# Modulated self-attention, then a two-layer windowed-attention transformer, with gated residuals

A Trainium2 kernel in raw Bass, and a series of changes to it. Each change is traced through the code, then its result is given.

The kernel runs five phases in turn: preparation, attention, its finish, a two-layer transformer and the output. Preparation projects the tokens, and Scalar, Vector and Pool split the queries and keys into bf16 parts that Sync saves to DRAM. Attention runs over batches and head groups: Vector takes row maxima, Pool's `negative_parts` splits their negatives into three bf16 parts, and Scalar applies the exponential. The transformer phase calls one slot function per compute engine through `iterate`, eight slots a pass, with passes 0, 1, `B` and `2 * B` unrolled and the others in `Fori` loops. Counted semaphores order the steps across engines, and `loaded` and `cleared` hold the transformer back until its constants and set-up writes are in place.

## The inputs

The reference program's inputs, by name, type and shape:

~~~text
L0_attn_x: float32 [4, 1024, 128]
L0_attn_Wq: float32 [128, 128]
L0_attn_bq: float32 [128]
L0_attn_Wk: float32 [128, 128]
L0_attn_bk: float32 [128]
L0_attn_Wv: float32 [128, 128]
L0_attn_bv: float32 [128]
L0_attn_Wo: float32 [128, 128]
L0_attn_bo: float32 [128]
L0_ffn_wqkv: float32 [2, 128, 1536]
L0_ffn_q_scale: float32 [2, 64]
L0_ffn_k_scale: float32 [2, 64]
L0_ffn_wo: float32 [2, 512, 128]
L0_ffn_ln_g: float32 [2, 128]
L0_ffn_ln_b: float32 [2, 128]
L0_ffn_w1: float32 [2, 128, 682]
L0_ffn_b1: float32 [2, 682]
L0_ffn_w2: float32 [2, 341, 128]
L0_ffn_b2: float32 [2, 128]
L0_c: float32 [4, 128]
L0_wmod: float32 [128, 768]
~~~

## The kernel

This version passes the check below. Parts that the changes do not touch are left out, as marked.

~~~python
from contextlib import ExitStack
import numpy as np
import concourse.bass as bass
from concourse import mybir
F32 = mybir.dt.float32
BF16 = mybir.dt.bfloat16
ALU = mybir.AluOpType
ACT = mybir.ActivationFunctionType
AX = mybir.AxisListType
P = 128
B, N, D = 4, 1024, 128
H, HD = 16, 8
TOK = B * N
CH = 512
NCH = TOK // CH
TPC = CH // P
TPB = N // P
GH = 4
NG = H // GH
PAIRS = H // 2
QROWS = (0, 1, 2, 0, 1, 0)
KROWS = (0, 0, 0, 1, 1, 2)
SROWS = HD * len(QROWS)
MROWS = 3
PROWS = 2 * SROWS
STACK = PROWS + 2 * MROWS
VW = 2 * HD
ATT_SCALE = float(1.0 / np.sqrt(np.float32(HD)))
EPS = 1e-5
SAVE_INC = 16 * 2 * len(QROWS)
FILL_INC = 16 * 4
# ... lines 32 to 39 left out
def prep_phase(nc, t, dram):
    with ExitStack() as ctx:
        def sb(name, shape, dt=F32):
            return ctx.enter_context(nc.sbuf_tensor(name, shape, dt))
        def sem(name):
            return ctx.enter_context(nc.semaphore(name))
# ... lines 46 to 59 left out
        banks = [ctx.enter_context(nc.psum_tensor(f"prep{i}", [P, CH], F32)) for i in range(7)]
# ... lines 61 to 84 left out
        low_ready = sem("low_ready")
        v_kept = sem("v_kept")
        block = ctx.enter_context(nc.Block())
        x_dram = dram["L0_attn_x"].rearrange("b (t p) d -> p (b t) d", p=P)
        consts = [
            (t["wmod"][:, :], dram["L0_wmod"]),
            (t["c_t"][:, :], dram["L0_c"].rearrange("b d -> d b")),
            (t["identity"][:, :], dram["identity"]),
            (t["center"][:, :], dram["center"]),
            (t["wq"][:, :], dram["L0_attn_Wq"]),
            (t["wk"][:, :], dram["L0_attn_Wk"]),
            (t["wv"][:, :], dram["L0_attn_Wv"]),
            (t["wo"][:, :], dram["L0_attn_Wo"]),
        ] + [(t["bias4"][:, i:i + 1], dram[f"L0_attn_{n}"].rearrange("(p a) -> p a", a=1))
             for i, n in enumerate(("bq", "bk", "bv", "bo"))]
        @block.sync
        def _(sp):
            for i in range(2):
                sp.dma_start(x_tok[:, i], x_dram[:, i * TPC:(i + 1) * TPC, :]).then_inc(x_loaded[i], 16)
            for dst, src in consts:
                sp.dma_start(dst, src, allow_slow_non_contiguous=True).then_inc(const_loaded, 16)
            def next_x(b):
                for i in range(2):
                    sp.wait_ge(x_turned, 2 * b + (i - 1))
                    sp.dma_start(x_tok[:, i], x_dram[:, bass.ds((2 * b + i) * TPC, TPC), :]
                                 ).then_inc(x_loaded[i], 16)
            def save_parts(b):
                sp.wait_ge(low_ready, 4 * b + 4)
                for w, rows in enumerate((QROWS, KROWS)):
                    for r, part in enumerate(rows):
                        sp.dma_start(t["part_rows"][w, :, r, :, bass.ds(b * N, N)],
                                     t["qk_parts"][:, w, part, bass.ds(b * N, N)]).then_inc(t["parts_saved"], 16)
            next_x(1)
            save_parts(0)
            sp.wait_ge(t["parts_saved"], SAVE_INC)
            sp.wait_ge(k_clear, 4)
            for j in range(NG):
                fill_stack(sp, t, 0, j)
            with sp.Fori(1, B - 1) as b:
                next_x(b + 1)
                save_parts(b)
            save_parts(B - 1)
        @block.gpsimd
        def _(pool):
            nc.gpsimd.memset(t["mean"][:, :], 1.0 / D).then_inc(gp, 1)
            nc.gpsimd.memset(t["v_slots"][:, :, :, :, HD:VW], 1.0).then_inc(gp, 1)
            nc.gpsimd.memset(t["eps_col"][:, :], EPS).then_inc(gp, 1)
            k_words = t["k_stack"][:, :, :].rearrange("p h n -> p (h n)").bitcast(mybir.dt.uint32)
            nc.gpsimd.memset(k_words, 0).then_inc(k_clear, 1)
            pool.wait_ge(k_clear, 1)
            nc.gpsimd.memset(t["k_stack"][PROWS:STACK, 1::2, :], 1.0).then_inc(k_clear, 1)
            pool.wait_ge(k_clear, 2)
            nc.gpsimd.memset(t["k_stack"][PROWS:PROWS + MROWS, 1::2, :], 0.0).then_inc(k_clear, 1)
            pool.wait_ge(k_clear, 3)
            nc.gpsimd.memset(t["k_stack"][PROWS:PROWS + MROWS, 0::2, :], 1.0).then_inc(k_clear, 1)
            pool.wait_ge(k_clear, 4)
            with pool.Fori(0, B) as b:
                for i in range(2):
                    for w in range(2):
                        where = bass.ds((2 * b + i) * CH, CH)
                        mid, low = t["qk_parts"][:, w, 1, where], t["qk_parts"][:, w, 2, where]
                        pool.wait_ge(rest_ready, 4 * b + (2 * i + w + 1))
                        nc.gpsimd.tensor_copy(mid, rest[:, i, w]).then_inc(mid_ready, 1)
                        pool.wait_ge(mid_ready, 4 * b + (2 * i + w + 1))
                        nc.gpsimd.tensor_tensor(low, rest[:, i, w], mid, ALU.subtract).then_inc(low_ready, 1)
        @block.scalar
        def _(act):
            act.wait_ge(const_loaded, 16 * len(consts))
            nc.scalar.activation(c_exp[:, :], t["c_t"][:, :], ACT.Exp, scale=-1.0).then_inc(c_exp_ready, 1)
            act.wait_ge(gp, 3)
            with act.Fori(0, B) as b:
                for i in range(2):
                    act.wait_ge(centred, 2 * b + (i + 1))
                    nc.scalar.activation(squares[:, i], bank_cv[i][:, :], ACT.Square).then_inc(squared, 1)
                for i in range(2):
                    act.wait_ge(var_ready, 2 * b + (i + 1))
                    nc.scalar.activation(log_var[:, i], bank_vk[i][:, :], ACT.Ln, bias=t["eps_col"][:, :]
                                         ).then_inc(log_ready, 1)
                    act.wait_ge(log_ready, 2 * b + (i + 1))
                    nc.scalar.activation(rstd[:, i], log_var[:, i], ACT.Exp, scale=-0.5).then_inc(rstd_ready, 1)
                for i in range(2):
                    for w, bank in enumerate((bank_xq[i], bank_vk[i])):
                        act.wait_ge(qk_ready, 4 * b + (2 * i + w + 1))
                        nc.scalar.activation(t["qk_parts"][:, w, 0, bass.ds((2 * b + i) * CH, CH)], bank[:, :],
                                             ACT.Identity, bias=t["bias4"][:, w:w + 1]).then_inc(high_ready, 1)
        @block.vector
        def _(dve):
            dve.wait_ge(c_exp_ready, 1)
            nc.vector.tensor_scalar(c_den[:, :], c_exp[:, :], 1.0, None, ALU.add).then_inc(silu_step, 1)
            dve.wait_ge(silu_step, 1)
            nc.vector.reciprocal(c_rec[:, :], c_den[:, :]).then_inc(silu_step, 1)
            dve.wait_ge(silu_step, 2)
            nc.vector.tensor_tensor(silu_c[:, :], t["c_t"][:, :], c_rec[:, :], ALU.mult).then_inc(silu_step, 1)
            nc.vector.tensor_copy(t["identity_bf"][:, :], t["identity"][:, :])
            dve.wait_ge(mod_ready, 1)
            mod = t["mod"]
            nc.vector.tensor_copy(mod[:, :, :], ps_mod[:, 0:6 * B].rearrange("p (s b) -> p s b", b=B)
                                  ).then_inc(mod_step, 1)
            nc.vector.tensor_tensor(t["wo_bv"][:, :], ps_mod[:, 6 * B:6 * B + 1], t["bias4"][:, 3:4], ALU.add
                                    ).then_inc(mod_step, 1)
            dve.wait_ge(mod_step, 2)
            for s in (1, 4):
                nc.vector.tensor_scalar(mod[:, s, :], mod[:, s, :], 1.0, None, ALU.add).then_inc(mod_step, 1)
            for n, s in enumerate((2, 5)):
                nc.vector.tensor_scalar(gate_sign[:, n], mod[:, s, :], 0.0, 2.0, ALU.is_ge, ALU.mult
                                        ).then_inc(mod_step, 1)
                nc.vector.tensor_scalar(gate_neg[:, n], mod[:, s, :], -1.0, 0.25, ALU.mult, ALU.max
                                        ).then_inc(mod_step, 1)
            dve.wait_ge(mod_step, 8)
# ... lines 194 to 196 left out
            for n, s in enumerate((2, 5)):
                nc.vector.scalar_tensor_tensor(out=mod[:, s, :], in0=gate_sign[:, n], scalar=-1.0,
                                               in1=gate_abs[:, n], op0=ALU.add, op1=ALU.mult).then_inc(mod_step, 1)
            dve.wait_ge(mod_step, 12)
            nc.vector.tensor_scalar(t["ga_bias"][:, :], mod[:, 2, :], t["wo_bv"][:, 0:1], None, ALU.mult
                                    ).then_inc(bias_ready, 1)
            with dve.Fori(0, B) as b:
                for i in range(2):
                    dve.wait_ge(x_turned, 2 * b + (i + 1))
                    nc.vector.tensor_copy(t["x_t"][:, bass.ds((2 * b + i) * CH, CH)], bank_xq[i][:, :]
                                          ).then_inc(x_kept, 1)
                for i in range(2):
# ... lines 209 to 212 left out
                    nc.vector.tensor_scalar(h_mod[:, i], normed[:, i], mod[:, 1, bass.ds(b, 1)],
                                            mod[:, 0, bass.ds(b, 1)], ALU.mult, ALU.add).then_inc(h_ready, 1)
                for i in range(2):
                    dve.wait_ge(v_ready, 2 * b + (i + 1))
                    nc.vector.tensor_copy(t["v_all"][:, bass.ds((2 * b + i) * TPC, TPC), :],
                                          bank_cv[i][:, :].rearrange("p (t f) -> p t f", t=TPC)).then_inc(v_kept, 1)
                    for w, bank in enumerate((bank_xq[i], bank_vk[i])):
                        dve.wait_ge(high_ready, 4 * b + (2 * i + w + 1))
                        nc.vector.scalar_tensor_tensor(out=rest[:, i, w], in0=bank[:, :],
                                                       scalar=t["bias4"][:, w:w + 1],
                                                       in1=t["qk_parts"][:, w, 0, bass.ds((2 * b + i) * CH, CH)],
                                                       op0=ALU.add, op1=ALU.subtract).then_inc(rest_ready, 1)
                dve.wait_ge(low_ready, 4 * b + 4)
        @block.tensor
# ... lines 227 to 263 left out
def attention_phase(nc, t, dram):
    KT = N // P
    QT = CH // P
    UNITS = 2 * KT * GH
    BLOCKS = 2 * KT
    POS = QT * GH + 1
    TURN = 2
    ROWS_INC = 16 * 2
    OUT_INC = 16
    with ExitStack() as ctx:
        def sb(name, shape, dt=F32):
            return ctx.enter_context(nc.sbuf_tensor(name, shape, dt))
        def sem(name):
            return ctx.enter_context(nc.semaphore(name))
        probs = sb("probs", [P, 2, GH, CH])
        row_max = sb("row_max", [P, 2, QT, GH])
        max_rest = sb("max_rest", [P, 2, QT, GH])
        zeros = sb("zeros", [P, QT, GH])
        max_parts = sb("max_parts", [P, 2, QT, GH, MROWS], BF16)
        max_rows = sb("max_rows", [GH * MROWS, 2, CH], BF16)
        head_out = sb("head_out", [P, 2, CH])
        ps_max = [ctx.enter_context(nc.psum_tensor(f"ps_max{i}", [P, N], F32)) for i in range(2)]
        ps_score = [ctx.enter_context(nc.psum_tensor(f"ps_score{i}", [P, CH], F32)) for i in range(2)]
        ps_out = [ctx.enter_context(nc.psum_tensor(f"ps_out{i}", [P, CH], F32)) for i in range(2)]
        stacked = t["stacked"]
        v_placed = [sem(f"v_placed{j}") for j in range(NG)]
        max_scores = sem("max_scores")
        max_taken = sem("max_taken")
        zeros_set = sem("zeros_set")
        part_step = sem("part_step")
        parts_ready = sem("parts_ready")
        rows_placed = [sem(f"rows_placed{c}") for c in range(2)]
        out_placed = [sem(f"out_placed{c}") for c in range(2)]
        probs_ready = sem("probs_ready")
        values_done = sem("values_done")
        out_kept = sem("out_kept")
        scores_ready = sem("scores_ready")
        block = ctx.enter_context(nc.Block())
# ... lines 302 to 308 left out
        def taken(g, p, first=False, last=False):
            if last:
                return 2 * POS * g
            return p + 1 if first and p < TURN else 2 * POS * g + p
        def rows_turned(g, c, last=False):
            return taken(g + 1, TURN, last=last) if c else taken(g, POS + TURN)
        @block.sync
        def _(sp):
# ... lines 317 to 327 left out
            def batch(b, last):
                for j in range(NG):
# ... lines 330 to 336 left out
                    if not last:
                        sp.wait_ge(scores_ready, UNITS * g + UNITS)
                        fill_stack(sp, t, b + 1, j)
            with sp.Fori(0, B - 1) as b:
                batch(b, False)
            batch(B - 1, True)
            for c in range(2):
                sp.wait_ge(out_placed[c], OUT_INC * NG * B + 1)
        @block.gpsimd
        def _(pool):
            def place_v(b, j):
                nc.gpsimd.tensor_copy(
                    t["v_slots"][:, j, :, :, 0:HD],
                    t["v_all"][:, bass.ds(b * TPB, TPB), GH * HD * j:GH * HD * (j + 1)]
                    .rearrange("p t (h d) -> p t h d", h=GH)).then_inc(v_placed[j], 1)
            def negative_parts(g, c, first=False):
                step = 4 * (2 * g + c)
                pool.wait_ge(max_taken, taken(g, POS * (c + 1) - 1, first))
                high, mid, low = (max_parts[:, c, :, :, k] for k in range(MROWS))
                nc.gpsimd.tensor_tensor(high, zeros[:, :, :], row_max[:, c], ALU.subtract).then_inc(part_step, 1)
                pool.wait_ge(part_step, step + 1)
                nc.gpsimd.tensor_tensor(max_rest[:, c], row_max[:, c], high, ALU.add).then_inc(part_step, 1)
                pool.wait_ge(part_step, step + 2)
                nc.gpsimd.tensor_tensor(mid, zeros[:, :, :], max_rest[:, c], ALU.subtract).then_inc(part_step, 1)
                pool.wait_ge(part_step, step + 3)
                nc.gpsimd.tensor_tensor(max_rest[:, c], max_rest[:, c], mid, ALU.add).then_inc(part_step, 1)
                pool.wait_ge(part_step, step + 4)
                nc.gpsimd.tensor_tensor(low, zeros[:, :, :], max_rest[:, c], ALU.subtract).then_inc(parts_ready, 1)
            nc.gpsimd.memset(zeros[:, :, :], 0.0).then_inc(zeros_set, 1)
            pool.wait_ge(zeros_set, 1)
            for j in range(NG):
                place_v(0, j)
            for c in range(2):
                negative_parts(0, c, True)
            def batch(b, last):
                for j in range(NG):
                    g = NG * b + j
                    if not (last and j == NG - 1):
                        for c in range(2):
                            negative_parts(g + 1, c)
                    if not last:
                        pool.wait_ge(values_done, BLOCKS * g + (BLOCKS + 2))
                        place_v(b + 1, j)
            with pool.Fori(0, B - 1) as b:
                batch(b, False)
            batch(B - 1, True)
        @block.scalar
        def _(act):
            act.sem_inc(values_done, 2)
            for c in range(2):
                act.sem_inc(out_placed[c], 1)
            def keep_out(g, c):
                act.wait_ge(values_done, BLOCKS * g + (KT * (c + 1) + 2))
                act.wait_ge(out_placed[c], OUT_INC * g + 1)
                nc.scalar.activation(head_out[:, c], ps_out[c][:, :], ACT.Copy).then_inc(out_kept, 1)
            def batch(b):
                for j in range(NG):
                    g = NG * b + j
                    for n in range(BLOCKS):
                        act.wait_ge(values_done, BLOCKS * g + (n + 1))
                        for h in range(GH):
                            u = GH * n + h
                            act.wait_ge(scores_ready, UNITS * g + (u + 1))
                            nc.scalar.activation(probs[:, n % 2, h], ps_score[u % 2][:, :], ACT.Exp,
                                                 scale=ATT_SCALE).then_inc(probs_ready, 1)
                        if n == KT:
                            keep_out(g, 0)
                    keep_out(g, 1)
            with act.Fori(0, B - 1) as b:
                batch(b)
            batch(B - 1)
        @block.vector
        def _(dve):
            for c in range(2):
                dve.sem_inc(rows_placed[c], 1)
                nc.vector.memset(ps_out[c][:, :], 0.0).then_inc(out_kept, 1)
            def first_pass(g, first=False, last=False):
                for c, k, p in positions(first, last):
                    dve.wait_ge(max_scores, taken(g, p, first, last))
                    if k is None:
                        turned = 1 - c
                        dve.wait_ge(rows_placed[turned], ROWS_INC * (g - turned) + 1)
                        nc.vector.tensor_copy(max_rows[:, turned, :],
                                              ps_max[p % 2][0:GH * MROWS, 0:CH // 2].bitcast(BF16)
                                              ).then_inc(max_taken, 1)
                    else:
                        if k == 0 and not first:
                            dve.wait_ge(parts_ready, 2 * g + (c - 1))
                        nc.vector.tensor_reduce(row_max[:, c, k // GH, k % GH:k % GH + 1], ps_max[p % 2][:, :],
                                                AX.X, ALU.max).then_inc(max_taken, 1)
            def batch(b, last):
                for j in range(NG):
                    g = NG * b + j
                    first_pass(g + 1, last=last and j == NG - 1)
            first_pass(0, first=True)
            with dve.Fori(0, B - 1) as b:
                batch(b, False)
            batch(B - 1, True)
        @block.tensor
        def _(pe):
            pe.sem_inc(probs_ready, 2)
            def first_pass(g, j, b, first=False, last=False):
                for c, k, p in positions(first, last):
# ... lines 440 to 444 left out
                    if k is None:
                        turned = 1 - c
                        pe.wait_ge(parts_ready, 2 * g + (turned + 1 - 2 * turned))
                        for q in range(QT):
                            mm = nc.tensor.transpose(
# ... lines 450 to 500 left out
def finish_attention_phase(nc, t, dram):
    with ExitStack() as ctx:
        def sb(name, shape, dt=F32):
            return ctx.enter_context(nc.sbuf_tensor(name, shape, dt))
        def sem(name):
            return ctx.enter_context(nc.semaphore(name))
# ... lines 507 to 515 left out
        ps = [ctx.enter_context(nc.psum_tensor(f"fin{i}", [P, CH], F32)) for i in range(6)]
# ... lines 517 to 534 left out
        def _(sp):
            def load(b, half):
                for k, dst in enumerate((numer, denom)):
                    sp.dma_start(dst[:, half, :], rows[k, :, :, bass.ds(b * N, N)]).then_inc(rows_loaded[half], 16)
            load(0, 0)
            load(1, 1)
            for b in range(2, B):
                sp.wait_ge(context_ready, 2 * (b - 1))
                load(b, b % 2)
        @block.gpsimd
        def _(pool):
            nc.gpsimd.memset(t["xa"][:, :, 0:1], 0.0).then_inc(edge, 1)
            nc.gpsimd.memset(t["xb"][:, :, 0:1], 0.0).then_inc(edge, 1)
            for b in range(B):
                for i in range(2):
                    n = 2 * b + i
                    pool.wait_ge(inverted, n + 1)
                    if n >= 2:
                        pool.wait_ge(projected, n - 1)
                    nc.gpsimd.tensor_tensor(context[:, i], numer[:, b % 2, i * CH:(i + 1) * CH], inverse[:, i],
                                            ALU.mult).then_inc(context_ready, 1)
        @block.scalar
        def _(act):
            for b in range(B):
                for i in range(2):
                    act.wait_ge(centred, 2 * b + i + 1)
                    nc.scalar.activation(squares[:, i], bank_c[i][:, :], ACT.Square).then_inc(squared, 1)
                    act.wait_ge(var_ready, 2 * b + i + 1)
                    nc.scalar.activation(log_var[:, i], bank_var[i][:, :], ACT.Ln, bias=t["eps_col"][:, :]
                                         ).then_inc(log_ready, 1)
                    act.wait_ge(log_ready, 2 * b + i + 1)
                    if b:
                        act.wait_ge(normed_ready, 2 * b + i - 1)
                    nc.scalar.activation(rstd[:, i], log_var[:, i], ACT.Exp, scale=-0.5).then_inc(rstd_ready, 1)
        @block.vector
        def _(dve):
# ... lines 571 to 577 left out
            for n in range(2 * B):
# ... lines 579 to 589 left out
                dve.wait_ge(rstd_ready, n + 1)
                nc.vector.tensor_tensor(normed[:, i], bank_c[i][:, :], rstd[:, i], ALU.mult).then_inc(normed_ready, 1)
                dve.wait_ge(normed_ready, n + 1)
                nc.vector.tensor_scalar(t["xa"][:, b, 1 + i * CH:1 + (i + 1) * CH], normed[:, i],
# ... lines 594 to 596 left out
        def _(pe):
            for n in range(2 * B):
                i = n % 2
                pe.wait_ge(context_ready, n + 1)
                if n >= 2:
                    pe.wait_ge(gated_ready, n - 1)
                nc.tensor.matmul(bank_attn[i][:, :], t["wo"][:, :], context[:, i], start=True, stop=True
                                 ).then_inc(projected, 1)
                pe.wait_ge(x_updated, n + 1)
                if n >= 2:
                    pe.wait_ge(normed_ready, n - 1)
                nc.tensor.matmul(bank_c[i][:, :], t["center"][:, :], t["x_t"][:, n * CH:(n + 1) * CH],
                                 start=True, stop=True).then_inc(centred, 1)
                pe.wait_ge(squared, n + 1)
                if n >= 2:
                    pe.wait_ge(log_ready, n - 1)
                nc.tensor.matmul(bank_var[i][:, :], t["mean"][:, :], squares[:, i], start=True, stop=True
                                 ).then_inc(var_ready, 1)
LH, LD = 8, 64
INNER = LH * LD
WINDOW = 64
HID = 341
HCH = ((0, 128), (128, 128), (256, HID - 256))
DEPTH = 2
TILES = DEPTH * B * TPB
CHUNKS = DEPTH * NCH
QK_SCALE = 8.0
NORM_SHIFT = 16
def after(engine, sem, count):
    if not (isinstance(count, int) and count <= 0):
        engine.wait_ge(sem, count)
def at_most(count, last):
    return min(count, last) if isinstance(count, int) else count
def transformer_phase(nc, t, dram):
    with ExitStack() as ctx:
        def sb(name, shape, dt=F32):
            return ctx.enter_context(nc.sbuf_tensor(name, shape, dt))
        def sem(name):
            return ctx.enter_context(nc.semaphore(name))
# ... lines 636 to 672 left out
        ps_qk = ctx.enter_context(nc.psum_tensor("ps_qk", [P, 2 * INNER], F32))
        ps_turn = ctx.enter_context(nc.psum_tensor("ps_turn", [P, 2 * INNER], F32))
        ps_sim = ctx.enter_context(nc.psum_tensor("ps_sim", [P, 2, 512], F32))
        ps_vo = ctx.enter_context(nc.psum_tensor("ps_vo", [P, INNER], F32))
        ps_mid = ctx.enter_context(nc.psum_tensor("ps_mid", [P, CH], F32))
# ... lines 678 to 723 left out
        LOADS = []
# ... lines 725 to 734 left out
                for c, (at, n) in enumerate(HCH):
                    LOADS.append((b1[0:n, l, 3 * k + c:3 * k + c + 1],
                                  dram["L0_ffn_b1"][l, HID * k + at:HID * k + at + n].rearrange("(p a) -> p a", a=1)))
            for w, name in enumerate(("L0_ffn_q_scale", "L0_ffn_k_scale")):
                src = dram[name][l:l + 1, :]
                LOADS.append((scales[:, l, w, 0, :], src.broadcast_to((P, LD))))
                LOADS.append((scales[:, l, w, 1, 0:LD // 2], src[:, LD // 2:].broadcast_to((P, LD // 2))))
                LOADS.append((scales[:, l, w, 1, LD // 2:], src[:, :LD // 2].broadcast_to((P, LD // 2))))
        LOADS += [(heads_t[:, :, :].rearrange("p a n -> p (a n)"), dram["rope"]),
                  (mid_h[:, 0:2 * P], dram["masks"])]
        @block.sync
        def _(sp):
            for dst, src in LOADS:
                sp.dma_start(dst, src).then_inc(loaded, 16)
            sp.wait_ge(loaded, 16 * len(LOADS))
        def iterate(engine, part):
            def eight(it, tile_layer, chunk_layer):
                for sigma in range(TPB):
                    part(it, sigma, tile_layer, chunk_layer)
            eight(0, 0, None)
            eight(1, 0, 0)
            with engine.Fori(2, B) as it:
                eight(it, 0, 0)
            eight(B, 1, 0)
            with engine.Fori(B + 1, 2 * B) as it:
                eight(it, 1, 1)
            eight(2 * B, None, 1)
        def tile_of(it, sigma, offset):
            n = TPB * it + (sigma - offset)
            if isinstance(n, int) and not 0 <= n < TILES:
                return None, None
            return n, (sigma - offset) % TPB
        def chunk_at(it, sigma):
            n = 2 * it + (sigma // 4 - 2)
            if isinstance(n, int) and not 0 <= n < CHUNKS:
                return None, None
            return n, sigma // 4
        OUT, CENTRE, VAR, SCALE, GATE, LINEAR, DOWN = 0, 1, 2, 3, (4, 5, 6), (7, 8, 9), 10
        def position(sigma, third):
            return 3 * (sigma % 4) + third
        def tensor_slot(pe, it, sigma, tile_layer, chunk_layer):
            def late(third):
                c, par = chunk_at(it, sigma)
                if c is None:
                    return
                l, p = chunk_layer, position(sigma, third)
                if p == OUT:
# ... lines 782 to 863 left out
            if n is not None:
# ... lines 865 to 868 left out
                for h in range(LH):
                    mm = nc.tensor.transpose(ps_turn[:, h * P:(h + 1) * P], probs[:, i % 2, h, :],
                                             t["identity"][:, :])
                mm.then_inc(probs_turned, 1)
            late(1)
# ... lines 874 to 888 left out
            if n is not None:
                after(pe, heads_ready, n + 1)
                after(pe, v_kept, at_most(n + 5, TILES))
                if tile_layer is None:
                    after(pe, heads_kept, n)
                for k in range(4):
                    mm = nc.tensor.transpose(ps_vo[:, k * P:(k + 1) * P], heads[:, i % 2, k * P:(k + 1) * P],
                                             t["identity"][:, :])
                mm.then_inc(heads_turned, 1)
        @block.tensor
        def _(pe):
            pe.wait_ge(loaded, 16 * len(LOADS))
            pe.wait_ge(cleared, 4)
            iterate(pe, lambda *a: tensor_slot(pe, *a))
        def scalar_slot(act, it, sigma, tile_layer, chunk_layer):
            def late(third):
                c, par = chunk_at(it, sigma)
                if c is None:
                    return
                l, p = chunk_layer, position(sigma, third)
                if p == CENTRE:
                    after(act, mid_centred, c + 1)
# ... lines 911 to 919 left out
                elif p == SCALE:
                    after(act, mid_normed, c + 1)
                    after(act, linear_done, 3 * c)
                    nc.scalar.activation(mid_h[:, :], mid_c[:, :], ACT.Identity, scale=ln_g[:, l:l + 1],
                                         bias=ln_b[:, l:l + 1]).then_inc(mid_h_ready, 1)
                elif p in GATE:
# ... lines 926 to 981 left out
                after(act, heads_turned, n + 1)
                if i % 4 == 0:
                    after(act, out_projected, 2 * it + (sigma - 4) // 4)
                nc.scalar.activation(heads_t[:, :, (i % 4) * P:(i % 4 + 1) * P],
                                     ps_vo[:, :].rearrange("p (a k) -> p a k", a=4), ACT.Copy
                                     ).then_inc(heads_kept, 1)
        @block.scalar
        def _(act):
            act.wait_ge(loaded, 16 * len(LOADS))
            act.wait_ge(cleared, 4)
            iterate(act, lambda *a: scalar_slot(act, *a))
        def vector_slot(dve, it, sigma, tile_layer, chunk_layer):
            b = it - 1 - B * (chunk_layer or 0)
            x_in, x_res = (t["xa"], t["xb"]) if chunk_layer == 0 else (t["xb"], t["xa"])
            def late(third):
                c, par = chunk_at(it, sigma)
                if c is None:
                    return
                l, p = chunk_layer, position(sigma, third)
                at0 = 1 + par * CH
# ... lines 1002 to 1022 left out
                elif p in LINEAR:
# ... lines 1024 to 1027 left out
                    nc.vector.scalar_tensor_tensor(out=hidden[0:n, k, :], in0=ps_mid[0:n, :],
                                                   scalar=b1[0:n, l, k:k + 1], in1=hidden[0:n, k, :],
                                                   op0=ALU.add, op1=ALU.mult).then_inc(hidden_ready, 1)
                elif p == DOWN:
                    after(dve, down_done, c + 1)
# ... lines 1033 to 1049 left out
            if n is not None:
# ... lines 1051 to 1055 left out
                nc.vector.tensor_tensor(probs[:, i % 2].rearrange("p (h a) k -> p h a k", a=2), sims,
                                        top[:, i % 2, :].rearrange("p (h a b) -> p h a b", a=2, b=1)
                                        .broadcast_to((P, LH // 2, 2, P)),
                                        ALU.subtract).then_inc(sim_shifted, 1)
            late(1)
            n, i = tile_of(it, sigma, 0)
            if n is not None:
                after(dve, inv_norm_ready, n + 1)
                after(dve, rotated, n - 1)
                nc.vector.tensor_tensor(
                    unit[:, i % 2, :].rearrange("p (h d) -> p h d", d=LD),
                    ps_qk[:, :].rearrange("p (h d) -> p h d", d=LD),
                    inv_norm[:, i % 2, :].rearrange("p (h a) -> p h a", a=1).broadcast_to((P, 2 * LH, LD)),
                    ALU.mult).then_inc(unit_ready, 1)
            n, i = tile_of(it, sigma, 3)
            if n is not None:
# ... lines 1072 to 1077 left out
                for a in range(2):
                    op = nc.vector.tensor_tensor(
                        heads[:, i % 2, a * 4 * LD:(a + 1) * 4 * LD].rearrange("p (h d) -> p h d", d=LD),
                        outs[:, a, :, 0:LD],
                        inv_sum[:, i % 2, 4 * a:4 * a + 4].rearrange("p (h d) -> p h d", d=1)
                        .broadcast_to((P, 4, LD)), ALU.mult)
                op.then_inc(heads_ready, 1)
            late(2)
        @block.vector
        def _(dve):
            nc.vector.memset(v_mix[:, :, :, :], 0.0).then_inc(cleared, 1)
            nc.vector.memset(k_t[:, :, :, :], 0.0).then_inc(cleared, 1)
            nc.vector.memset(norm_bias[:, :], float(0.5 * NORM_SHIFT * np.log(2.0)))
            nc.vector.memset(x_mid[:, 0, 0:1], 0.0)
            dve.wait_ge(cleared, 2)
            nc.vector.memset(v_mix[:, :, :, LD:LD + 1], 1.0)
            nc.vector.memset(v_aug[:, :, :, LD:LD + 1], 1.0).then_inc(cleared, 1)
            dve.wait_ge(loaded, 16 * len(LOADS))
            nc.vector.tensor_copy(masks[:, :, :].rearrange("p a k -> p (a k)"), mid_h[:, 0:2 * P]).then_inc(cleared, 1)
            iterate(dve, lambda *a: vector_slot(dve, *a))
        def gpsimd_slot(pool, it, sigma, tile_layer, chunk_layer):
            if tile_layer is not None and sigma % 4 == 0:
                c, par = 2 * it + sigma // 4, sigma // 4
                b = it - B * tile_layer
                src = (t["xa"], t["xb"])[tile_layer]
                if tile_layer:
                    after(pool, x_out, c - (NCH - 1))
                after(pool, v_done, 4 * (c - 1))
                for lo in (0, 64):
                    first = par * CH + (lo == 0)
                    op = nc.gpsimd.tensor_copy(shifted[lo:lo + 64, par, :],
                                               src[lo:lo + 64, bass.ds(b, 1), first:first + CH]
                                               .rearrange("p a n -> p (a n)"))
# ... lines 1111 to 1113 left out
            if n is not None:
# ... lines 1115 to 1122 left out
                for w in range(2):
                    nc.gpsimd.tensor_tensor(a_out[:, w], x[:, w], tab(0)[:, w].broadcast_to((P, LH, LD)), ALU.mult
                                            ).then_inc(rope_step, 1)
                for half in range(2):
                    d, e = half * LD // 2, (1 - half) * LD // 2
                    for w in range(2):
                        nc.gpsimd.tensor_tensor(b_out[:, w, :, d:d + LD // 2], x[:, w, :, e:e + LD // 2],
                                                tab(1)[:, w, :, d:d + LD // 2].broadcast_to((P, LH, LD // 2)),
                                                ALU.mult).then_inc(rope_step, 1)
                pool.wait_ge(rope_step, 6 * n + 6)
                nc.gpsimd.tensor_tensor(turned[:, i % 2, :], turned[:, i % 2, :], turn_sin[:, :], ALU.add
# ... lines 1134 to 1136 left out
        def _(pool):
            pool.wait_ge(loaded, 16 * len(LOADS))
            for l in range(DEPTH):
                for part in range(2):
                    for w in range(2):
                        nc.gpsimd.tensor_tensor(
                            table[:, l, part, :, w, :], rope[:, part, :, w, :],
                            scales[:, l, w, part:part + 1, :].broadcast_to((P, TPB, LD)), ALU.mult
                        ).then_inc(table_ready, 1)
            pool.wait_ge(table_ready, 8)
            iterate(pool, lambda *a: gpsimd_slot(pool, *a))
def output_phase(nc, t, out):
    with ExitStack() as ctx:
        def sem(name):
            return ctx.enter_context(nc.semaphore(name))
        total = ctx.enter_context(nc.sbuf_tensor("total", [P, 2, CH], F32))
        rows = ctx.enter_context(nc.sbuf_tensor("rows", [P, 2, CH], F32))
        ps = [ctx.enter_context(nc.psum_tensor(f"o_turn{i}", [P, CH], F32)) for i in range(2)]
        total_ready = sem("total_ready")
        o_turned = sem("o_turned")
        o_kept = sem("o_kept")
        stored = [sem(f"stored{i}") for i in range(2)]
        block = ctx.enter_context(nc.Block())
        out_v = out.rearrange("b (t p) d -> p (b t) d", p=P)
        @block.vector
        def _(dve):
            for n in range(NCH):
                b, i = divmod(n, 2)
                if n >= 2:
                    dve.wait_ge(o_turned, n - 1)
                nc.vector.scalar_tensor_tensor(out=total[:, i], in0=t["xa"][:, b, 1 + i * CH:1 + (i + 1) * CH],
                                               scalar=t["mod"][:, 5, b:b + 1], in1=t["x_t"][:, n * CH:(n + 1) * CH],
                                               op0=ALU.mult, op1=ALU.add).then_inc(total_ready, 1)
        @block.tensor
        def _(pe):
            for n in range(NCH):
                i = n % 2
                pe.wait_ge(total_ready, n + 1)
                if n >= 2:
                    pe.wait_ge(o_kept, n - 1)
                for k in range(TPC):
                    mm = nc.tensor.transpose(ps[i][:, k * P:(k + 1) * P], total[:, i, k * P:(k + 1) * P],
                                             t["identity"][:, :])
                mm.then_inc(o_turned, 1)
        @block.scalar
        def _(act):
            for n in range(NCH):
                i = n % 2
                act.wait_ge(o_turned, n + 1)
                if n >= 2:
                    act.wait_ge(stored[i], 16 * (n // 2))
                nc.scalar.activation(rows[:, i], ps[i][:, :], ACT.Copy).then_inc(o_kept, 1)
        @block.sync
        def _(sp):
            for n in range(NCH):
                i = n % 2
                sp.wait_ge(o_kept, n + 1)
                sp.dma_start(out_v[:, n * TPC:(n + 1) * TPC, :], rows[:, i].rearrange("p (t d) -> p t d", d=D)
                             ).then_inc(stored[i], 16)
            for i in range(2):
                sp.wait_ge(stored[i], 16 * (NCH // 2))
def build(nc, dram, out):
    with ExitStack() as whole:
        t = {}
        def sb(name, shape, dt=F32, scope=whole):
            t[name] = scope.enter_context(nc.sbuf_tensor(name, shape, dt))
# ... lines 1203 to 1214 left out
        t["part_rows"] = nc.dram_tensor("part_rows", (2, H, len(QROWS), HD, TOK), BF16, kind="Internal").ap()
        t["head_rows"] = nc.dram_tensor("head_rows", (NG, P, TOK), F32, kind="Internal").ap()
        with ExitStack() as first:
# ... lines 1218 to 1225 left out
            t["parts_saved"] = first.enter_context(nc.semaphore("parts_saved"))
            t["stacked"] = [first.enter_context(nc.semaphore(f"stacked{j}")) for j in range(NG)]
            sb("v_slots", [P, NG, TPB, GH, VW], scope=first)
            prep_phase(nc, t, dram)
            attention_phase(nc, t, dram)
        with ExitStack() as second:
            sb("xa", [P, B, N + 1], scope=second)
            sb("xb", [P, B, N + 1], scope=second)
            finish_attention_phase(nc, t, dram)
            transformer_phase(nc, t, dram)
            output_phase(nc, t, out)
def shape_constants():
    eye = np.eye(P, dtype=np.float32)
    half = np.arange(0, LD, 2, dtype=np.float32)
    inv_freq = (np.float32(1.0) / np.power(np.float32(10000.0), half / np.float32(LD))).astype(np.float32)
    tok = np.arange(N, dtype=np.float32)
    freqs = np.tile(tok[:, None] * inv_freq[None, :], (1, 2)).astype(np.float64)
    base = ((half + np.float32(0.4 * LD)) / np.float32(1.4 * LD)).astype(np.float64)
    power = ((tok - N // 2) / np.float32(WINDOW // 2)).astype(np.float64)
    scale = np.tile(base[None, :] ** power[:, None], (1, 2))
    sign = np.where(np.arange(LD) < LD // 2, -1.0, 1.0)
    rope = np.empty((N, 2, 2, LD), np.float64)
    for w, s in enumerate((scale, 1.0 / scale)):
        rope[:, 0, w] = np.cos(freqs) * s
        rope[:, 1, w] = np.sin(freqs) * sign * s
    rope = rope.reshape(TPB, P, 2, 2, LD).transpose(1, 2, 0, 3, 4).reshape(P, -1).astype(np.float32)
    masks = np.full((P, 2, P), -1e30, np.float32)
    a, b = np.arange(WINDOW)[:, None], np.arange(WINDOW)[None, :]
    own, before = np.where(b <= a, 0.0, -1e30), np.where(b >= a, 0.0, -1e30)
    for v in range(2):
        masks[:WINDOW, v, :WINDOW] = own
        if v:
            masks[:WINDOW, v, WINDOW:] = before
        masks[WINDOW:, v, :WINDOW] = before
        masks[WINDOW:, v, WINDOW:] = own
    return {"identity": eye, "center": eye - np.float32(1.0 / D),
            "rope": rope, "masks": masks.reshape(P, 2 * P)}
_INS = ["L0_attn_x", "L0_attn_Wq", "L0_attn_bq", "L0_attn_Wk", "L0_attn_bk", "L0_attn_Wv", "L0_attn_bv",
        "L0_attn_Wo", "L0_attn_bo", "L0_ffn_wqkv", "L0_ffn_q_scale", "L0_ffn_k_scale", "L0_ffn_wo", "L0_ffn_ln_g",
        "L0_ffn_ln_b", "L0_ffn_w1", "L0_ffn_b1", "L0_ffn_w2", "L0_ffn_b2", "L0_c", "L0_wmod"]
def kernel(**inputs):
    import concourse.bacc as _bacc
    from concourse.bass_utils import run_bass_kernel_spmd as _run
    nc = _bacc.Bacc("TRN2", target_bir_lowering=False, num_devices=1)
    arrays = {name: np.ascontiguousarray(inputs[name]) for name in _INS}
    arrays.update(shape_constants())
    dram = {name: nc.dram_tensor(f"in_{name}_dram", a.shape, mybir.dt.from_np(a.dtype), kind="ExternalInput").ap()
            for name, a in arrays.items()}
    out = nc.dram_tensor("out_0_dram", (B, N, D), F32, kind="ExternalOutput").ap()
    build(nc, dram, out)
    r = _run(nc, [{f"in_{name}_dram": a for name, a in arrays.items()}], core_ids=[0])
    return r.results[0]["out_0_dram"]
~~~

## The check

Each version is built for the chip and then run in the instruction-level simulator with its race detector on. The run must end, and the outputs must be finite and agree with the reference within bounds. A version can fail by a data race (a PSUM bank conflict among them), a semaphore race, a deadlock, NaN or inf, wrong values, a read of memory that it has not written, or a refusal by the build. The simulator fills memory that was never written with NaN and refuses most reads of bytes that still belong to an earlier tile.

## Change 1, to the kernel above

~~~diff
--- before.py
+++ after.py
@@ -91,6 +91,7 @@
             (t["c_t"][:, :], dram["L0_c"].rearrange("b d -> d b")),
             (t["identity"][:, :], dram["identity"]),
             (t["center"][:, :], dram["center"]),
+            (t["identity_bf"][:, :], dram["identity_bf"]),
             (t["wq"][:, :], dram["L0_attn_Wq"]),
             (t["wk"][:, :], dram["L0_attn_Wk"]),
             (t["wv"][:, :], dram["L0_attn_Wv"]),
@@ -175,7 +176,6 @@
             nc.vector.reciprocal(c_rec[:, :], c_den[:, :]).then_inc(silu_step, 1)
             dve.wait_ge(silu_step, 2)
             nc.vector.tensor_tensor(silu_c[:, :], t["c_t"][:, :], c_rec[:, :], ALU.mult).then_inc(silu_step, 1)
-            nc.vector.tensor_copy(t["identity_bf"][:, :], t["identity"][:, :])
             dve.wait_ge(mod_ready, 1)
             mod = t["mod"]
             nc.vector.tensor_copy(mod[:, :, :], ps_mod[:, 0:6 * B].rearrange("p (s b) -> p s b", b=B)
@@ -741,7 +741,7 @@
                 LOADS.append((scales[:, l, w, 1, 0:LD // 2], src[:, LD // 2:].broadcast_to((P, LD // 2))))
                 LOADS.append((scales[:, l, w, 1, LD // 2:], src[:, :LD // 2].broadcast_to((P, LD // 2))))
         LOADS += [(heads_t[:, :, :].rearrange("p a n -> p (a n)"), dram["rope"]),
-                  (mid_h[:, 0:2 * P], dram["masks"])]
+                  (masks[:, :, :].rearrange("p a k -> p (a k)"), dram["masks"])]
         @block.sync
         def _(sp):
             for dst, src in LOADS:
@@ -898,7 +898,7 @@
         @block.tensor
         def _(pe):
             pe.wait_ge(loaded, 16 * len(LOADS))
-            pe.wait_ge(cleared, 4)
+            pe.wait_ge(cleared, 3)
             iterate(pe, lambda *a: tensor_slot(pe, *a))
         def scalar_slot(act, it, sigma, tile_layer, chunk_layer):
             def late(third):
@@ -988,7 +988,7 @@
         @block.scalar
         def _(act):
             act.wait_ge(loaded, 16 * len(LOADS))
-            act.wait_ge(cleared, 4)
+            act.wait_ge(cleared, 3)
             iterate(act, lambda *a: scalar_slot(act, *a))
         def vector_slot(dve, it, sigma, tile_layer, chunk_layer):
             b = it - 1 - B * (chunk_layer or 0)
@@ -1093,7 +1093,6 @@
             nc.vector.memset(v_mix[:, :, :, LD:LD + 1], 1.0)
             nc.vector.memset(v_aug[:, :, :, LD:LD + 1], 1.0).then_inc(cleared, 1)
             dve.wait_ge(loaded, 16 * len(LOADS))
-            nc.vector.tensor_copy(masks[:, :, :].rearrange("p a k -> p (a k)"), mid_h[:, 0:2 * P]).then_inc(cleared, 1)
             iterate(dve, lambda *a: vector_slot(dve, *a))
         def gpsimd_slot(pool, it, sigma, tile_layer, chunk_layer):
             if tile_layer is not None and sigma % 4 == 0:
@@ -1235,6 +1234,7 @@
             transformer_phase(nc, t, dram)
             output_phase(nc, t, out)
 def shape_constants():
+    import ml_dtypes
     eye = np.eye(P, dtype=np.float32)
     half = np.arange(0, LD, 2, dtype=np.float32)
     inv_freq = (np.float32(1.0) / np.power(np.float32(10000.0), half / np.float32(LD))).astype(np.float32)
@@ -1258,8 +1258,8 @@
             masks[:WINDOW, v, WINDOW:] = before
         masks[WINDOW:, v, :WINDOW] = before
         masks[WINDOW:, v, WINDOW:] = own
-    return {"identity": eye, "center": eye - np.float32(1.0 / D),
-            "rope": rope, "masks": masks.reshape(P, 2 * P)}
+    return {"identity": eye, "identity_bf": eye.astype(ml_dtypes.bfloat16), "center": eye - np.float32(1.0 / D),
+            "rope": rope, "masks": masks.reshape(P, 2 * P).astype(ml_dtypes.bfloat16)}
 _INS = ["L0_attn_x", "L0_attn_Wq", "L0_attn_bq", "L0_attn_Wk", "L0_attn_bk", "L0_attn_Wv", "L0_attn_bv",
         "L0_attn_Wo", "L0_attn_bo", "L0_ffn_wqkv", "L0_ffn_q_scale", "L0_ffn_k_scale", "L0_ffn_wo", "L0_ffn_ln_g",
         "L0_ffn_ln_b", "L0_ffn_w1", "L0_ffn_b1", "L0_ffn_w2", "L0_ffn_b2", "L0_c", "L0_wmod"]
~~~

The change loads `identity_bf` and `masks` from DRAM as bf16 arrays in place of two Vector copies, and lowers two waits on `cleared` from 4 to 3. Two things are to be checked: whether the dtypes of the `identity_bf` and `masks` tiles equal those of their DRAM sources, and whether `cleared` at 3 covers every Vector set-up write that the tensor and scalar blocks depend on.

`shape_constants` now returns `eye.astype(ml_dtypes.bfloat16)` and masks cast alike, and `mybir.dt.from_np(a.dtype)` carries that type to DRAM. Both tiles were filled from fp32 by a Vector copy, `masks` by a detour through `mid_h`. A load between equal types would need no detour, so it is a cast: the Trainium skill's page "DMA: Bandwidth & Descriptors" leaves casting DMAs to GpSimd. The printed head names one tile type besides `F32`, namely `BF16`, so source and tile agree. `consts` grows from 12 entries to 13 and Scalar's wait from 192 to 208. Vector's first instruction waits on `c_exp_ready`, so `identity_bf` lands before the old copy's place.

`cleared` is raised by the memsets of `v_mix`, `k_t` and `v_aug`, which makes 3. The memsets of `norm_bias`, `x_mid` and the ones column of `v_mix` stand ahead of the `v_aug` memset in Vector's strict FIFO queue, an order on which the passing kernel's count of 4 relied as well. The fourth count belonged to the copy alone. `masks` is now an entry of `LOADS`, for which the tensor, scalar and vector blocks wait, and `mid_h` has no set-up reader left to protect.

Verdict: it passes the check.

Result: the version passed the check.

## Change 2, to the kernel above

~~~diff
--- before.py
+++ after.py
@@ -289,7 +289,6 @@
         v_placed = [sem(f"v_placed{j}") for j in range(NG)]
         max_scores = sem("max_scores")
         max_taken = sem("max_taken")
-        zeros_set = sem("zeros_set")
         part_step = sem("part_step")
         parts_ready = sem("parts_ready")
         rows_placed = [sem(f"rows_placed{c}") for c in range(2)]
@@ -353,17 +352,15 @@
                 step = 4 * (2 * g + c)
                 pool.wait_ge(max_taken, taken(g, POS * (c + 1) - 1, first))
                 high, mid, low = (max_parts[:, c, :, :, k] for k in range(MROWS))
-                nc.gpsimd.tensor_tensor(high, zeros[:, :, :], row_max[:, c], ALU.subtract).then_inc(part_step, 1)
+                nc.gpsimd.tensor_scalar(high, row_max[:, c], -1.0, None, ALU.mult).then_inc(part_step, 1)
                 pool.wait_ge(part_step, step + 1)
                 nc.gpsimd.tensor_tensor(max_rest[:, c], row_max[:, c], high, ALU.add).then_inc(part_step, 1)
                 pool.wait_ge(part_step, step + 2)
-                nc.gpsimd.tensor_tensor(mid, zeros[:, :, :], max_rest[:, c], ALU.subtract).then_inc(part_step, 1)
+                nc.gpsimd.tensor_scalar(mid, max_rest[:, c], -1.0, None, ALU.mult).then_inc(part_step, 1)
                 pool.wait_ge(part_step, step + 3)
                 nc.gpsimd.tensor_tensor(max_rest[:, c], max_rest[:, c], mid, ALU.add).then_inc(part_step, 1)
                 pool.wait_ge(part_step, step + 4)
-                nc.gpsimd.tensor_tensor(low, zeros[:, :, :], max_rest[:, c], ALU.subtract).then_inc(parts_ready, 1)
-            nc.gpsimd.memset(zeros[:, :, :], 0.0).then_inc(zeros_set, 1)
-            pool.wait_ge(zeros_set, 1)
+                nc.gpsimd.tensor_scalar(low, max_rest[:, c], -1.0, None, ALU.mult).then_inc(parts_ready, 1)
             for j in range(NG):
                 place_v(0, j)
             for c in range(2):
~~~

The change computes the negated parts in `negative_parts` by multiplying by -1.0 with `tensor_scalar`, and removes the memset of `zeros` and the semaphore `zeros_set`. Two things are to be checked: whether `high`, `mid` and `low` receive the same bf16 values as the subtraction from `zeros` gave, and whether the counts of `part_step` and `parts_ready` still order each step after the one it reads.

`row_max` and `max_rest` are fp32, and `max_parts`, which `high`, `mid` and `low` view, is `BF16`. Pool's ordinary elementwise path computes in fp32, by the Trainium skill's page "GPSIMD Engine Reference". There 0 - x and x * -1.0 are both exactly -x, and the same value is then rounded to bf16. Only a zero can differ, in its sign, and adding either zero changes no sum. The shapes also agree: each operand is `[P, QT, GH]`.

Each replaced instruction keeps its increment. A call raises `part_step` four times and `parts_ready` once. With `step = 4 * (2 * g + c)` equal to the total of all earlier calls, `step + 1` to `step + 4` are met by this call's own `high`, first sum, `mid` and second sum. Every step thus waits for the one whose result it reads, and `low` waits for the second sum.

The memset and `zeros_set` served only the three subtractions. `place_v`, now Pool's first instruction, reads `v_all` and writes `v_slots`, so it needs neither.

Verdict: it passes the check.

Result: the version passed the check.

## Change 3, on top of change 1

~~~diff
--- before.py
+++ after.py
@@ -91,7 +91,6 @@
             (t["c_t"][:, :], dram["L0_c"].rearrange("b d -> d b")),
             (t["identity"][:, :], dram["identity"]),
             (t["center"][:, :], dram["center"]),
-            (t["identity_bf"][:, :], dram["identity_bf"]),
             (t["wq"][:, :], dram["L0_attn_Wq"]),
             (t["wk"][:, :], dram["L0_attn_Wk"]),
             (t["wv"][:, :], dram["L0_attn_Wv"]),
@@ -752,8 +751,7 @@
                 for sigma in range(TPB):
                     part(it, sigma, tile_layer, chunk_layer)
             eight(0, 0, None)
-            eight(1, 0, 0)
-            with engine.Fori(2, B) as it:
+            with engine.Fori(1, B) as it:
                 eight(it, 0, 0)
             eight(B, 1, 0)
             with engine.Fori(B + 1, 2 * B) as it:
~~~

The change removes the DMA of `identity_bf` from `consts` and runs pass 1 of `iterate` inside the loop, which now starts at 1. Two things are to be checked: whether every wait count and index computed from the loop register is valid at `it` equal to 1, and whether `identity_bf` is written before its first reader.

In the loop `it` is a register expression, so `tile_of` and `chunk_at` skip their integer tests. At 1, `chunk_at` gives chunks 0 and 1, and the printed tile offsets 0 and 3 give tiles 5 to 15. The count `3 * c` for `linear_done` is 0 or 3, the one for `out_projected` is 1 or 2, and `n + 5` stays below `TILES`, which is 64. `b` in `vector_slot` is 0. The layer arguments are those of `eight(1, 0, 0)`. These counts and indices hold.

`identity_bf` had one writer in the version it starts from: its entry in `consts`, since the Vector copy was already deleted. With the entry gone, the DRAM array still exists but nothing moves it. `consts` shrinks to 12 and Scalar's `16 * len(consts)` to 192, so preparation is not held up and the run goes on into attention.

There the bf16 `max_parts` are transposed on the tensor engine, against an identity, into what Vector reads as `.bitcast(BF16)`. The bf16 identity is unwritten when it is read, long before the transformer's loop starts. On a chip the transposes would use leftover bytes.

Verdict: it reads memory that it has not written, or goes out of bounds.

Result: the version read memory that it had not written, or went out of bounds.

~~~text
RuntimeError: Attempt to read data for sbuf tensor identity_bf (id: 7) accessed memory that's uninitialized
~~~

## Change 4, on top of change 1

~~~diff
--- before.py
+++ after.py
@@ -988,7 +988,7 @@
         @block.scalar
         def _(act):
             act.wait_ge(loaded, 16 * len(LOADS))
-            act.wait_ge(cleared, 3)
+            act.wait_ge(cleared, 4)
             iterate(act, lambda *a: scalar_slot(act, *a))
         def vector_slot(dve, it, sigma, tile_layer, chunk_layer):
             b = it - 1 - B * (chunk_layer or 0)
~~~

The change raises the scalar block's initial wait on `cleared` from 3 to 4. Two things are to be checked: whether the set-up values the scalar block uses, `norm_bias` among them, are written before `scalar_slot` first runs, and whether the increments of `cleared` reach the count for which the scalar block waits.

`nc.vector.memset(norm_bias[:, :], ...)` carries no increment, but it precedes the `v_aug` memset, which gives `cleared` its third count. Vector's queue is strict FIFO, as the Trainium skill's page "PSUM — Partial Sum Buffer" states. At 3 the values that Scalar uses are therefore in place, and a larger count would protect nothing more.

The increments are the `v_mix` memset (1), the `k_t` memset (2) and the `v_aug` memset (3). The copy that once made 4 is absent from the version it starts from. After the third, Vector waits on `loaded` and goes straight to `iterate`.

Scalar now needs 4 and holds at 3, before its first `scalar_slot`. Its increments `heads_kept` and `mid_h_ready` stay at 0, so `ps_vo` is never emptied into `heads_t` and no chunk gets its `mid_h`. The tensor block passes its wait of 3 and still cannot finish the phase. Scalar's part of `output_phase` lies behind the same wait, so `o_kept` stays at 0 and Sync's `sp.wait_ge(o_kept, n + 1)` is never met for `n` equal to 0. The machine deadlocks.

Verdict: it deadlocks.

Result: the version deadlocked.

~~~text
DeadlockException: Deadlock detected!
simulate(): machine quiescent with 54 timeline(s) still parked — deadlock:
  core 0 I-11122: parked on SemWait { wait: SyncWait { sync_type: semaphore, id: 165, ant_name: Some("f_cleared"), wait_mode: sem_ge_imm, wait_value: Some(4), wait_reg: None }, receive_overhead_ns: 4 }
  core 0 I-12444: parked on SemWait { wait: SyncWait { sync_type: semaphore, id: 173, ant_name: Some("f_squared"), wait_mode: sem_ge_imm, wait_value: Some(1), wait_reg: None }, receive_overhead_ns: 7 }
  core 0 I-12446: parked on DeviceAcquire { device: Engine { engine: DVE, component: WAIT_STAGE }, role: OTHER, parts: DeviceParts { mask: 65535, mode: 0 } }
  core 0 I-12448: parked on DeviceAcquire { device: Engine { engine: DVE, component: WAIT_STAGE }, role: OTHER, parts: DeviceParts { mask: 65535, mode: 0 } }
[cut]
~~~
